# A change to a kernel

A Trainium2 kernel in Tile for eight cores. Each change is traced through the code before it is run; then its result is given, and at the end why.

## The inputs

From the reference program:

~~~python
kernel_name = 'mk_adj_resnorm_d4_adj_512_f62af0'
~~~

The reference program's inputs, by name, type and shape, before any split over the cores:

~~~text
x: bfloat16 [128, 64, 512]
adj: bfloat16 [128, 64, 64]
L0_gnn_Wv: bfloat16 [512, 512]
L0_gnn_bv: bfloat16 [512]
L0_gnn_aw: bfloat16 [1024, 1]
L0_gnn_ab: bfloat16 [1]
L0_gnn_Wk: bfloat16 [3, 512, 512]
L0_gnn_bk: bfloat16 [3, 512]
L1_gnn_W1: bfloat16 [512, 512]
L1_gnn_b1: bfloat16 [512]
L1_gnn_W2: bfloat16 [512, 512]
L1_gnn_b2: bfloat16 [512]
L1_gnn_W3: bfloat16 [512, 512]
L1_gnn_b3: bfloat16 [512]
L2_gnn_Wq_w: bfloat16 [512, 512]
L2_gnn_Wq_b: bfloat16 [512]
L2_gnn_Wk_w: bfloat16 [512, 512]
L2_gnn_Wk_b: bfloat16 [512]
L2_gnn_Wv_w: bfloat16 [512, 512]
L2_gnn_Wv_b: bfloat16 [512]
L3_gnn_W_qk: bfloat16 [128, 512]
L3_gnn_W_v: bfloat16 [512, 512]
~~~

## The kernel

This version passes the check below.

~~~python
from concourse import mybir
F32 = mybir.dt.float32
BF = mybir.dt.bfloat16
AF = mybir.ActivationFunctionType
OP = mybir.AluOpType
AX = mybir.AxisListType
ALL = ("core_a", "core_b", "hbm")
N_T = 8
G_T = 2
N_G = N_T // G_T
W_G = G_T * 128
def input_shard_spec():
    return {
        "x": (ALL, None, None),
        "adj": (ALL, None, None),
        "L2_gnn_Wq_w": (None, ("core_a", "core_b")),
        "L2_gnn_Wk_w": (None, "hbm"),
    }
def kernel(tc, ins, outs):
    nc = tc.nc
    out = outs[0]
    groups8 = [list(range(8))]
    V, S, P, T, SP = nc.vector, nc.scalar, nc.gpsimd, nc.tensor, nc.sync
    with (
        tc.sbuf_pool(name="wts", bufs=1) as wp,
        tc.sbuf_pool(name="act", bufs=2) as ap2,
        tc.sbuf_pool(name="tiles", bufs=4) as tp,
        tc.sbuf_pool(name="small", bufs=4) as sp,
        tc.psum_pool(name="big", bufs=6) as pb,
        tc.psum_pool(name="tiny", bufs=2) as pt,
    ):
        xrows = ins["x"].rearrange("g n d -> (g n) d")
        xT = [None] * N_G
        x_sb = [wp.tile([128, G_T, 512], BF, name=f"x_sb{g}") for g in range(N_G)]
        wk = [wp.tile([128, 4, 512], BF, name=f"wk{k}") for k in range(3)]
        early = wp.tile([128, 4096], BF, name="early", tag="sh0")
        wvT = early[:, 0:2048].rearrange("p (c o) -> p c o", c=4)
        wk_s = early[:, 2048:3072].rearrange("p (c o) -> p c o", c=4)
        wq_s = early[:, 3072:3584].rearrange("p (c o) -> p c o", c=4)
        w1 = wp.tile([128, 4, 512], BF, name="w1")
        w2 = wp.tile([128, 4, 512], BF, name="w2")
        w3 = wp.tile([128, 4, 512], BF, name="w3")
        wv2T = wp.tile([128, 4, 512], BF, name="wv2T")
        wqkT = wp.tile([128, 4, 128], BF, name="wqkT")
        wv3T = wp.tile([128, 4, 512], BF, name="wv3T")
        rows = wp.tile([12, 128], BF, name="rows")
        rows2 = wp.tile([12, 128], BF, name="rows2")
        a_c = wp.tile([128, N_T, 64], BF, name="a_c")
        early2 = wp.tile([128, 4096], BF, name="early2", tag="sh1")
        bk_b = early2[:, 0:1536].rearrange("p (k o) -> p k o", k=3)
        a_bd = early2[:, 1536:2560].rearrange("p (t n) -> p t n", t=N_T)
        bvrep = early2[:, 2560:3072].rearrange("p (c n) -> p c n", c=4)
        b3_b = wp.tile([128, 512], BF, name="b3_b")
        bv2_b = wp.tile([128, 512], BF, name="bv2_b")
        ab_b = wp.tile([128, 1], BF, name="ab_b")
        def wview(name):
            return ins[name].rearrange("(c p) o -> p c o", p=128)
        def wkview(k):
            return ins["L0_gnn_Wk"][k].rearrange("(c p) o -> p c o", p=128)
        def load_x(g):
            SP.dma_start(out=x_sb[g][:], in_=xrows[g * W_G : g * W_G + W_G, :].rearrange("(t p) d -> p t d", p=128))
        S.dma_start(out=rows[0:8, :], in_=ins["L0_gnn_aw"].rearrange("(s f) o -> s (f o)", f=128))
        load_x(0)
        S.dma_start(out=wk[2][:], in_=wkview(2))
        P.dma_start(out=rows[8:12, :], in_=ins["L0_gnn_bv"].rearrange("(s f) -> s f", f=128))
        load_x(1)
        SP.dma_start_transpose(out=wvT, in_=ins["L0_gnn_Wv"][:, :])
        P.dma_start(out=ab_b[:], in_=ins["L0_gnn_ab"][:].partition_broadcast(128))
        S.dma_start(out=a_c[:], in_=ins["adj"].rearrange("(t g) i j -> (g i) t j", g=2))
        load_x(2)
        load_x(3)
        for i, n in enumerate(["L1_gnn_b1", "L1_gnn_b2", "L2_gnn_Wq_b"]):
            P.dma_start(out=rows2[4 * i : 4 * i + 4, :], in_=ins[n].rearrange("(s f) -> s f", f=128))
        S.dma_start(out=wk[1][:], in_=wkview(1))
        SP.dma_start(out=wk[0][:], in_=wkview(0))
        SP.dma_start(out=bk_b, in_=ins["L0_gnn_bk"][:, :].partition_broadcast(128))
        SP.dma_start(out=w1[:], in_=wview("L1_gnn_W1"))
        SP.dma_start(out=b3_b[:], in_=ins["L1_gnn_b3"][:].partition_broadcast(128))
        SP.dma_start(out=w2[:], in_=wview("L1_gnn_W2"))
        SP.dma_start_transpose(out=wv2T[:], in_=ins["L2_gnn_Wv_w"][:, :])
        SP.dma_start_transpose(out=wqkT[:], in_=ins["L3_gnn_W_qk"][:, :])
        SP.dma_start_transpose(out=wv3T[:], in_=ins["L3_gnn_W_v"][:, :])
        SP.dma_start(out=wq_s, in_=wview("L2_gnn_Wq_w"))
        SP.dma_start(out=wk_s, in_=wview("L2_gnn_Wk_w"))
        SP.dma_start(out=w3[:], in_=wview("L1_gnn_W3"))
        SP.dma_start(out=bv2_b[:], in_=ins["L2_gnn_Wv_b"][:].partition_broadcast(128))
        ident = wp.tile([128, 128], BF, name="ident")
        identf = wp.tile([128, 128], F32, name="identf")
        ones = wp.tile([128, 128], BF, name="ones")
        mhalf = wp.tile([128, G_T], F32, name="mhalf")
        V.memset(ones[:], 1.0)
        P.affine_select(out=ident[:], in_=ones[:], pattern=[[-1, 128]], compare_op=OP.is_equal, fill=0.0, base=0, channel_multiplier=1)
        V.memset(mhalf[:], -0.5)
        V.tensor_copy(out=identf[:], in_=ident[:])
        t_bd = [wp.tile([128, 2 * G_T, 128], BF, name=f"t_bd{b}") for b in range(N_G // 2)]
        wt_bd = [wp.tile([128, G_T, 128], BF, name=f"wt_bd{g}") for g in range(N_G)]
        V.memset(a_bd, 0.0)
        for b in range(N_G // 2):
            V.memset(t_bd[b][:], 0.0)
        for g in range(N_G):
            V.memset(wt_bd[g][:], 0.0)
        cols = wp.tile([128, 12], BF, name="cols")
        colsf = wp.tile([128, 4], F32, name="colsf")
        cols2 = wp.tile([128, 12], BF, name="cols2")
        cols2f = wp.tile([128, 12], F32, name="cols2f")
        wva = wp.tile([128, 4, 2], BF, name="wva")
        cst = wp.tile([128, 1], F32, name="cst")
        def columns2():
            ps = pt.tile([128, 12], BF, name="tiny")
            T.transpose(ps[:], rows2[:], ident[0:12, 0:12])
            V.tensor_copy(out=cols2[:], in_=ps[:])
            V.tensor_copy(out=cols2f[:], in_=ps[:])
        def attention_vectors():
            ps = pt.tile([128, 12], BF, name="tiny")
            T.transpose(ps[:], rows[:], ident[0:12, 0:12])
            V.tensor_copy(out=cols[:], in_=ps[:])
            V.tensor_copy(out=colsf[:], in_=ps[:, 8:12])
            aw2 = cols[:, 0:8].rearrange("p (s c) -> p c s", s=2)
            for c in range(4):
                V.tensor_scalar(out=bvrep[:, c, :], in0=ones[:], scalar1=colsf[:, c : c + 1], scalar2=None, op0=OP.mult)
            wva_ps = pt.tile([128, 5, 2], F32, name="tiny")
            for ic in range(4):
                for c in range(4):
                    T.matmul(wva_ps[:, ic, :], lhsT=wvT[:, c, ic * 128 : ic * 128 + 128], rhs=aw2[:, c, :], start=c == 0, stop=c == 3)
            for c in range(4):
                T.matmul(wva_ps[:, 4, :], lhsT=bvrep[:, c, :], rhs=aw2[:, c, :], start=c == 0, stop=c == 3)
            V.tensor_copy(out=wva[:], in_=wva_ps[:, 0:4, :])
            V.tensor_reduce(out=cst[:], in_=wva_ps[:, 4, :], axis=AX.X, op=OP.add)
            V.tensor_tensor(out=cst[:], in0=cst[:], in1=ab_b[:], op=OP.add)
        for h in range(2):
            q = slice(64 * h, 64 * h + 64)
            P.tensor_copy(out=a_bd[q, :, q], in_=a_c[q, :, :])
        at_bd = wp.tile([128, N_T, 128], BF, name="at_bd")
        def adj_t():
            at_ps = pb.tile([128, N_T, 128], BF, name="big")
            for t in range(N_T):
                T.transpose(at_ps[:, t, :], a_bd[:, t, :], ident[:])
            V.tensor_copy(out=at_bd[:], in_=at_ps[:])
        bsum = wp.tile([128, 512], F32, name="bsum")
        P.tensor_tensor(out=bsum[:], in0=bk_b[:, 0, :], in1=bk_b[:, 1, :], op=OP.add)
        P.tensor_tensor(out=bsum[:], in0=bsum[:], in1=bk_b[:, 2, :], op=OP.add)
        def proj(ps, xt, k, w, first=True, last=True):
            for c in range(4):
                T.matmul(ps[:], lhsT=xt[:, c, k * 128 : k * 128 + 128], rhs=w[:, c, :], start=first and c == 0, stop=last and c == 3)
        def bank():
            return pb.tile([128, 512], F32, name="big")
        def keep(ps, name):
            t = tp.tile([128, 512], BF, name=name, tag="mid", bufs=10)
            S.copy(t[:], ps[:])
            return t
        def layernorm(rs, name):
            mv = sp.tile([128, G_T, 2], F32, name="mv")
            for k, r in enumerate(rs):
                st = sp.tile([128, 6], F32, name="st")
                V.bn_stats(out=st[:], in_=r[:])
                V.bn_aggr(out=mv[:, k, :], in_=st[:])
            rstd = sp.tile([128, G_T], F32, name="rstd")
            P.tensor_scalar(out=rstd[:], in0=mv[:, :, 1], scalar1=1e-5, scalar2=None, op0=OP.add)
            nb = sp.tile([128, 1], F32, name="nb")
            P.tensor_scalar(out=nb[:], in0=mv[:, 0, 0:1], scalar1=-1.0, scalar2=None, op0=OP.mult)
            P.tensor_tensor(out=rstd[:], in0=rstd[:], in1=mhalf[:], op=OP.pow)
            P.tensor_tensor(out=nb[:], in0=nb[:], in1=rstd[:, 0:1], op=OP.mult)
            ys = [tp.tile([128, 512], BF, name=name, tag="xr", bufs=16) for _ in rs]
            S.activation(ys[0][:], rs[0][:], AF.Identity, bias=nb[:], scale=rstd[:, 0:1])
            V.tensor_scalar(out=ys[1][:], in0=rs[1][:], scalar1=mv[:, 1, 0:1], scalar2=rstd[:, 1:2], op0=OP.subtract, op1=OP.mult)
            return ys
        def rtile():
            return tp.tile([128, 512], F32, name="r", bufs=6)
        def transposed(xs, name, eng, tag="fT", bufs=8):
            dst = ap2.tile([128, 4, W_G], BF, name=name, tag=tag, bufs=bufs)
            for k, x in enumerate(xs):
                ps = pt.tile([128, 4, 128], BF, name="tiny")
                for c in range(4):
                    T.transpose(ps[:, c, :], x[:, c * 128 : c * 128 + 128], ident[:])
                if eng is S:
                    S.copy(dst[:, :, k * 128 : k * 128 + 128], ps[:])
                else:
                    V.tensor_copy(out=dst[:, :, k * 128 : k * 128 + 128], in_=ps[:])
            return dst
        T_B = 2 * G_T
        tb = {}
        def transition_scores(b):
            s_ps = pt.tile([128, T_B, 2], F32, name="tiny")
            for k in range(T_B):
                for c in range(4):
                    T.matmul(s_ps[:, k, :], lhsT=xT[2 * b + k // G_T][:, c, k % G_T * 128 : k % G_T * 128 + 128], rhs=wva[:, c, :], start=c == 0, stop=c == 3)
            s_sb = sp.tile([128, T_B, 2], F32, name="s_sb", bufs=2)
            V.tensor_copy(out=s_sb[:], in_=s_ps[:])
            dj = sp.tile([128, T_B, 128], BF, name="dj", bufs=1)
            for k in range(T_B):
                if k % 2:
                    S.mul(dj[:, k, :], ident[:], s_sb[:, k, 0:1])
                else:
                    V.tensor_scalar(out=dj[:, k, :], in0=ident[:], scalar1=s_sb[:, k, 0:1], scalar2=None, op0=OP.mult)
            si = sp.tile([128, T_B], F32, name="si", bufs=2)
            V.tensor_scalar(out=si[:], in0=s_sb[:, :, 1], scalar1=cst[:], scalar2=None, op0=OP.add)
            tb[b] = dj, si
        def transition_softmax(b):
            dj, si = tb[b]
            e_ps = pb.tile([128, T_B, 128], F32, name="big")
            T.matmul(e_ps[:], lhsT=ones[:], rhs=dj[:], start=True, stop=True)
            e = sp.tile([128, T_B, 64], F32, name="eb", bufs=1)
            for h in range(2):
                q = slice(64 * h, 64 * h + 64)
                V.tensor_tensor(out=e[q, :, :], in0=e_ps[q, :, q], in1=si[q, :].unsqueeze(2).to_broadcast([64, T_B, 64]), op=OP.add)
            V.scalar_tensor_tensor(out=e[:], in0=e[:], scalar=0.2, in1=e[:], op0=OP.mult, op1=OP.max)
            S.activation(e[:], e[:], AF.Exp)
            V.tensor_tensor(out=e[:], in0=e[:], in1=a_c[:, b * T_B : b * T_B + T_B, :], op=OP.mult)
            rsum = sp.tile([128, T_B], F32, name="rsum", bufs=2)
            V.tensor_reduce(out=rsum[:], in_=e[:], axis=AX.X, op=OP.add)
            V.tensor_scalar(out=rsum[:], in0=rsum[:], scalar1=1e-12, scalar2=None, op0=OP.add)
            V.reciprocal(out=rsum[:], in_=rsum[:])
            for h in range(2):
                q = slice(64 * h, 64 * h + 64)
                V.tensor_tensor(out=t_bd[b][q, :, q], in0=e[q, :, :], in1=rsum[q, :].unsqueeze(2).to_broadcast([64, T_B, 64]), op=OP.mult)
        def transition_t(b):
            tt_ps = pt.tile([128, T_B, 128], BF, name="tiny")
            for k in range(T_B):
                T.transpose(tt_ps[:, k, :], t_bd[b][:, k, :], ident[:])
            tt = ap2.tile([128, T_B, 128], BF, name="tt", bufs=2)
            S.copy(tt[:], tt_ps[:])
            for g in range(2):
                tt_bd[2 * b + g] = tt[:, g * G_T : g * G_T + G_T, :]
        tt_bd = [None] * N_G
        KS = range(G_T)
        def l0_t(g):
            xT[g] = transposed([x_sb[g][:, k, :] for k in KS], "xT", V if g % 2 else S, "xT", N_G)
        u2, u1, x1 = {}, {}, {}
        def l0_u2(g, k):
            ps = bank()
            proj(ps, xT[g], k, wk[2])
            u2[g, k] = keep(ps, "u2")
        def l0_u1(g, k):
            ps = bank()
            proj(ps, xT[g], k, wk[1], last=False)
            T.matmul(ps[:], lhsT=tt_bd[g][:, k, :], rhs=u2[g, k][:], start=False, stop=True)
            u1[g, k] = keep(ps, "u1")
        def l0_h(g):
            rs = []
            for k in KS:
                ps = bank()
                proj(ps, xT[g], k, wk[0], last=False)
                T.matmul(ps[:], lhsT=tt_bd[g][:, k, :], rhs=u1[g, k][:], start=False, stop=True)
                h = rtile()
                V.tensor_tensor(out=h[:], in0=ps[:], in1=bsum[:], op=OP.add)
                V.scalar_tensor_tensor(out=h[:], in0=h[:], scalar=0.0, in1=x_sb[g][:, k, :], op0=OP.max, op1=OP.add)
                rs.append(h)
            x1[g] = layernorm(rs, "x1")
        zT, y1T, y2T, s2, s3, xb, x2 = ({} for _ in range(7))
        def feat(name):
            return ap2.tile([128, 4, W_G], BF, name=name, tag="fT", bufs=8)
        def biased(xs, row):
            res = []
            for x in xs:
                b = tp.tile([128, 512], F32, name="xb", bufs=6)
                P.tensor_tensor(out=b[:], in0=x[:], in1=row[:], op=OP.add)
                res.append(b)
            return res
        def l1_z(g):
            zT[g] = feat("zT")
            for k in KS:
                ps = pb.tile([128, 4, 128], F32, name="big")
                for c in range(4):
                    T.matmul(ps[:, c, :], lhsT=x1[g][k][:, c * 128 : c * 128 + 128], rhs=at_bd[:, g * G_T + k, :], start=True, stop=True)
                S.copy(zT[g][:, :, k * 128 : k * 128 + 128], ps[:])
            xb[g] = biased(x1[g], b3_b)
        def l1_y1(g):
            y1T[g] = feat("y1T")
            for o2 in range(2):
                ps = pb.tile([128, 2, W_G], F32, name="big")
                for o in range(2):
                    oc = 2 * o2 + o
                    for c in range(4):
                        T.matmul(ps[:, o, :], lhsT=w1[:, c, oc * 128 : oc * 128 + 128], rhs=zT[g][:, c, :], start=c == 0, stop=c == 3)
                for o in range(2):
                    oc = 2 * o2 + o
                    S.activation(y1T[g][:, oc, :], ps[:, o, :], AF.Relu, bias=cols2f[:, oc : oc + 1])
        def l1_s2(g, k):
            ps = bank()
            proj(ps, y1T[g], k, w2)
            s2[g, k] = keep(ps, "s2")
        def l1_y2(g):
            y2T[g] = feat("y2T")
            for o2 in range(2):
                ps = pb.tile([128, 2, W_G], F32, name="big")
                for o in range(2):
                    oc = 2 * o2 + o
                    for k in KS:
                        T.matmul(ps[:, o, k * 128 : k * 128 + 128], lhsT=s2[g, k][:, oc * 128 : oc * 128 + 128], rhs=at_bd[:, g * G_T + k, :], start=True, stop=True)
                for o in range(2):
                    oc = 2 * o2 + o
                    V.tensor_scalar(out=y2T[g][:, oc, :], in0=ps[:, o, :], scalar1=cols2f[:, 4 + oc : 5 + oc], scalar2=0.0, op0=OP.add, op1=OP.max)
        def l1_s3(g, k):
            ps = bank()
            proj(ps, y2T[g], k, w3)
            s3[g, k] = keep(ps, "s3")
        def l1_out(g):
            rs = []
            for k in KS:
                ps = bank()
                T.matmul(ps[:], lhsT=at_bd[:, g * G_T + k, :], rhs=s3[g, k][:], start=True, stop=True)
                r = rtile()
                V.tensor_tensor(out=r[:], in0=ps[:], in1=xb[g][k][:], op=OP.add)
                rs.append(r)
            x2[g] = layernorm(rs, "x2")
        x2T, pT, x3T, v2, x3, pr, v3 = ({} for _ in range(7))
        def l2_t(g):
            x2T[g] = transposed(x2[g], "x2T", V)
            xb[g] = biased(x2[g], bv2_b)
        ex = {}
        def l2_p(g):
            m_all, cvec = ex["m"]
            pT[g] = feat("pT")
            for o2 in range(2):
                ps = pb.tile([128, 2, W_G], F32, name="big")
                for o in range(2):
                    oc = 2 * o2 + o
                    for c in range(4):
                        T.matmul(ps[:, o, :], lhsT=m_all[:, 2 * c + oc // 2, (oc % 2) * 128 : (oc % 2) * 128 + 128], rhs=x2T[g][:, c, :], start=c == 0, stop=c == 3)
                for o in range(2):
                    oc = 2 * o2 + o
                    S.activation(pT[g][:, oc, :], ps[:, o, :], AF.Identity, bias=cvec[:, oc : oc + 1])
        def l2_s(g):
            ps = pb.tile([128, G_T, 128], F32, name="big")
            for k in KS:
                for c in range(4):
                    T.matmul(ps[:, k, :], lhsT=x2T[g][:, c, k * 128 : k * 128 + 128], rhs=pT[g][:, c, k * 128 : k * 128 + 128], start=c == 0, stop=c == 3)
            e = sp.tile([128, G_T, 64], F32, name="e", bufs=2)
            for h in range(2):
                q = slice(64 * h, 64 * h + 64)
                S.activation(e[q, :, :], ps[q, :, q], AF.Exp)
                V.tensor_tensor(out=wt_bd[g][q, :, q], in0=e[q, :, :], in1=at_bd[q, g * G_T : g * G_T + G_T, q], op=OP.mult)
        def l2_v(g, k):
            ps = bank()
            proj(ps, x2T[g], k, wv2T)
            v2[g, k] = keep(ps, "v2")
        def l2_o(g):
            den = pt.tile([128, G_T], F32, name="tiny")
            for k in KS:
                T.matmul(den[:, k : k + 1], lhsT=wt_bd[g][:, k, :], rhs=ones[:, 0:1], start=True, stop=True)
            rden = sp.tile([128, G_T], F32, name="rden")
            V.reciprocal(out=rden[:], in_=den[:])
            rs = []
            for k in KS:
                ps = bank()
                T.matmul(ps[:], lhsT=wt_bd[g][:, k, :], rhs=v2[g, k][:], start=True, stop=True)
                r = rtile()
                V.scalar_tensor_tensor(out=r[:], in0=ps[:], scalar=rden[:, k : k + 1], in1=xb[g][k][:], op0=OP.mult, op1=OP.add)
                rs.append(r)
            x3[g] = layernorm(rs, "x3")
        def l3_t(g):
            x3T[g] = transposed(x3[g], "x3T", S)
        l3 = {}
        def l3_qk(g):
            qk = pb.tile([128, G_T, 128], F32, name="big")
            for k in KS:
                for c in range(4):
                    T.matmul(qk[:, k, :], lhsT=x3T[g][:, c, k * 128 : k * 128 + 128], rhs=wqkT[:, c, :], start=c == 0, stop=c == 3)
            kk = sp.tile([128, G_T, 64], BF, name="kk", bufs=2)
            qq = sp.tile([128, G_T, 64], F32, name="qq", bufs=2)
            V.tensor_copy(out=kk[:], in_=qk[:, :, 64:128])
            S.mul(qq[:], qk[:, :, 0:64], 0.125)
            l3[g] = qq, kk
        def l3_ak(g):
            qq, kk = l3[g]
            ak = pt.tile([128, G_T, 64], F32, name="tiny")
            for k in KS:
                T.matmul(ak[:, k, :], lhsT=at_bd[:, g * G_T + k, :], rhs=kk[:, k, :], start=True, stop=True)
            V.tensor_tensor(out=qq[:], in0=qq[:], in1=ak[:], op=OP.mult)
            w = sp.tile([128, G_T], F32, name="w")
            V.tensor_reduce(out=w[:], in_=qq[:], axis=AX.X, op=OP.add)
            l3[g] = w
        def l3_sm(g):
            wT = pt.tile([G_T, 128], F32, name="tiny")
            T.transpose(wT[:], l3[g][:], identf[:])
            mx = sp.tile([G_T, 2], F32, name="mx")
            wv = wT[:].rearrange("k (g n) -> k g n", g=2)
            V.tensor_reduce(out=mx[:], in_=wv, axis=AX.X, op=OP.max)
            ew = sp.tile([G_T, 2, 64], F32, name="ew")
            V.tensor_tensor(out=ew[:], in0=wv, in1=mx[:].unsqueeze(2).to_broadcast([G_T, 2, 64]), op=OP.subtract)
            S.activation(ew[:], ew[:], AF.Exp)
            sm = sp.tile([G_T, 2], F32, name="sm")
            V.tensor_reduce(out=sm[:], in_=ew[:], axis=AX.X, op=OP.add)
            V.reciprocal(out=sm[:], in_=sm[:])
            V.tensor_tensor(out=ew[:], in0=ew[:], in1=sm[:].unsqueeze(2).to_broadcast([G_T, 2, 64]), op=OP.mult)
            l3[g] = ew
        def l3_p(g):
            p_ps = pt.tile([128, G_T], F32, name="tiny")
            T.transpose(p_ps[:], l3[g][:].rearrange("k g n -> k (g n)"), identf[0:G_T, 0:G_T])
            pr[g] = sp.tile([128, G_T], F32, name="pr")
            V.tensor_copy(out=pr[g][:], in_=p_ps[:])
        every = []
        orows = out.rearrange("(r t g) n d -> t (g n) r d", r=8, t=N_T)
        def l3_v(g, k):
            v3[g, k] = bank()
            proj(v3[g, k], x3T[g], k, wv3T)
        def l3_o(g):
            rs = []
            for k in KS:
                r = rtile()
                V.scalar_tensor_tensor(out=r[:], in0=v3[g, k][:], scalar=pr[g][:, k : k + 1], in1=x3[g][k][:], op0=OP.mult, op1=OP.add)
                rs.append(r)
            for k, o in enumerate(layernorm(rs, "o")):
                t = g * G_T + k
                cc = ex["cc"]
                inc = cc.remote_dma_broadcast_einops(every[t][:], o[:], remote_sem=cc.sems[t], repeat="R p f -> S p R f")
                cc.wait_inc(cc.sems[t], inc, acquire=[every[t][:]])
                SP.dma_start(out=orows[t], in_=every[t][:])
        def exchange_m():
            m_mine = wp.tile([128, 260], BF, name="m_mine")
            m_all = wp.tile([128, 8, 260], BF, name="m_all")
            for i, w in enumerate((wvT, wv2T, wqkT, wv3T)):
                P.tensor_copy(out=m_all[:, i, 0:1], in_=w[:, 3, 127:128])
            m_ps = pb.tile([128, 256], F32, name="big")
            for c in range(4):
                T.matmul(m_ps[:], lhsT=wq_s[:, c, :], rhs=wk_s[:, c, :], start=c == 0, stop=c == 3)
            S.copy(m_mine[:, 0:256], m_ps[:])
            c_ps = pt.tile([128, 2], F32, name="tiny")
            for h in range(2):
                for c in range(4):
                    T.matmul(c_ps[:, h : h + 1], lhsT=wk_s[:, c, h * 128 : h * 128 + 128], rhs=cols2[:, 8 + c : 9 + c], start=c == 0, stop=c == 3)
            V.tensor_copy(out=m_mine[:, 256:258], in_=c_ps[:])
            V.tensor_tensor(out=m_mine[:, 258:260], in0=c_ps[:], in1=m_mine[:, 256:258], op=OP.subtract)
            with tc.collective(replica_groups=groups8, shared_outs=[m_all[:]], sems=1) as cc:
                inc = cc.remote_dma_broadcast_einops(m_all[:], m_mine[:], remote_sem=cc.sems[0], repeat="R p f -> S p R f")
                cc.wait_inc(cc.sems[0], inc, acquire=[m_all[:]])
            cvec = wp.tile([128, 2, 2], F32, name="cvec")
            P.tensor_tensor(out=cvec[:], in0=m_all[:, 0:2, 256:258], in1=m_all[:, 0:2, 258:260], op=OP.add)
            ex["m"] = m_all, cvec[:].rearrange("p a b -> p (a b)")
        pair = lambda f: lambda g: [f(g, k) for k in KS]
        u2_, u1_, s2_, s3_, v_, v3_ = map(pair, (l0_u2, l0_u1, l1_s2, l1_s3, l2_v, l3_v))
        order = [
            (l0_t, 0), (u2_, 0), (l0_t, 1), (attention_vectors,), (transition_scores, 0), (u2_, 1), (transition_softmax, 0),
            (l0_t, 2), (u2_, 2), (l0_t, 3), (transition_scores, 1), (transition_t, 0), (u1_, 0), (transition_softmax, 1), (u2_, 3), (l0_h, 0),
            (u1_, 1), (transition_t, 1), (l0_h, 1), (u1_, 2), (adj_t,), (columns2,), (u1_, 3),
            (l1_z, 0), (l1_y1, 0), (l0_h, 2), (l1_z, 1), (s2_, 0), (l1_y1, 1), (l0_h, 3), (exchange_m,),
            (l1_y2, 0), (l1_z, 2), (s2_, 1), (s3_, 0), (l1_y1, 2), (l1_y2, 1), (l1_out, 0), (l1_z, 3),
            (s2_, 2), (s3_, 1), (l2_t, 0), (l2_p, 0), (l1_y2, 2), (l1_out, 1), (l1_y1, 3), (v_, 0),
            (l2_s, 0), (s3_, 2), (l2_t, 1), (l2_o, 0), (s2_, 3), (l2_p, 1), (l1_out, 2), (l1_y2, 3),
            (v_, 1), (l2_s, 1), (l3_t, 0), (s3_, 3), (l3_qk, 0), (l2_o, 1), (l2_t, 2), (l3_ak, 0), (l2_p, 2), (l3_sm, 0), (v3_, 0), (l3_p, 0), (l3_o, 0),
            (l1_out, 3), (v_, 2), (l2_s, 2), (l3_t, 1), (l3_qk, 1), (l2_o, 2), (l2_t, 3), (l3_ak, 1), (l2_p, 3), (l3_sm, 1), (v3_, 1), (l3_p, 1), (l3_o, 1),
            (v_, 3), (l2_s, 3), (l3_t, 2), (l3_qk, 2), (l2_o, 3), (l3_ak, 2), (v3_, 2), (l3_sm, 2), (l3_p, 2), (l3_o, 2),
            (l3_t, 3), (l3_qk, 3), (l3_ak, 3), (v3_, 3), (l3_sm, 3), (l3_p, 3), (l3_o, 3),
        ]
        split = next(i for i, e in enumerate(order) if e[0] is l3_t)
        with tc.manual_schedule(engines={mybir.EngineType.PE}):
            for fn, *args in order[:split]:
                fn(*args)
        every += [wp.tile([128, 8, 512], BF, name=f"every{t}", tag=f"sh{t}" if t < 2 else f"every{t}") for t in range(N_T)]
        with tc.collective(replica_groups=groups8, shared_outs=[e[:] for e in every], sems=N_T) as cc:
            ex["cc"] = cc
            with tc.manual_schedule(engines={mybir.EngineType.PE}):
                for fn, *args in order[split:]:
                    fn(*args)
~~~

## The check

Each version is built for the chip and then run in the instruction-level simulator with its race detector on. The run must end, and the outputs must be finite and agree with the reference within bounds. A version can fail by a data race, a semaphore race, a deadlock, NaN or inf, wrong values, a read of memory that it has not written, or a refusal by the build. The simulator fills memory that was never written with NaN and refuses most reads of bytes that still belong to an earlier tile. Tile gives a tile its slot at its first write; tiles of one tag take their slots in the order in which the code first writes them, while other ready work may be reordered; a deadlock over slots is found when the kernel is built.

## Change 1, to the kernel above

~~~diff
--- before.py
+++ after.py
@@ -1,4 +1,5 @@
 from concourse import mybir
+from concourse.libnrt import PhysicalAddress, get_dma_mask_from_physical, logical_to_physical_core_id
 F32 = mybir.dt.float32
 BF = mybir.dt.bfloat16
 AF = mybir.ActivationFunctionType
@@ -16,6 +17,12 @@
         "L2_gnn_Wq_w": (None, ("core_a", "core_b")),
         "L2_gnn_Wk_w": (None, "hbm"),
     }
+def to_rank0(arm):
+    first = arm.logical - arm.logical % 8
+    phys = [logical_to_physical_core_id(first + r, arm.node_id_4, trn_type="TRN2") for r in range(8)]
+    masks = [get_dma_mask_from_physical(p, phys[0]) for p in phys]
+    assert phys[arm.logical % 8] == arm.pa.phys
+    return arm.logical % 8, PhysicalAddress.from_phys(phys[0]), masks
 def kernel(tc, ins, outs):
     nc = tc.nc
     out = outs[0]
@@ -33,7 +40,7 @@
         xT = [None] * N_G
         x_sb = [wp.tile([128, G_T, 512], BF, name=f"x_sb{g}") for g in range(N_G)]
         wk = [wp.tile([128, 4, 512], BF, name=f"wk{k}") for k in range(3)]
-        early = wp.tile([128, 4096], BF, name="early", tag="sh0")
+        early = wp.tile([128, 3584], BF, name="early", tag="sh0")
         wvT = early[:, 0:2048].rearrange("p (c o) -> p c o", c=4)
         wk_s = early[:, 2048:3072].rearrange("p (c o) -> p c o", c=4)
         wq_s = early[:, 3072:3584].rearrange("p (c o) -> p c o", c=4)
@@ -46,7 +53,7 @@
         rows = wp.tile([12, 128], BF, name="rows")
         rows2 = wp.tile([12, 128], BF, name="rows2")
         a_c = wp.tile([128, N_T, 64], BF, name="a_c")
-        early2 = wp.tile([128, 4096], BF, name="early2", tag="sh1")
+        early2 = wp.tile([128, 3584], BF, name="early2", tag="sh1")
         bk_b = early2[:, 0:1536].rearrange("p (k o) -> p k o", k=3)
         a_bd = early2[:, 1536:2560].rearrange("p (t n) -> p t n", t=N_T)
         bvrep = early2[:, 2560:3072].rearrange("p (c n) -> p c n", c=4)
@@ -400,12 +407,21 @@
                 r = rtile()
                 V.scalar_tensor_tensor(out=r[:], in0=v3[g, k][:], scalar=pr[g][:, k : k + 1], in1=x3[g][k][:], op0=OP.mult, op1=OP.add)
                 rs.append(r)
-            for k, o in enumerate(layernorm(rs, "o")):
-                t = g * G_T + k
-                cc = ex["cc"]
-                inc = cc.remote_dma_broadcast_einops(every[t][:], o[:], remote_sem=cc.sems[t], repeat="R p f -> S p R f")
-                cc.wait_inc(cc.sems[t], inc, acquire=[every[t][:]])
-                SP.dma_start(out=orows[t], in_=every[t][:])
+            os = layernorm(rs, "o")
+            cc = ex["cc"]
+            ts = [g * G_T + k for k in KS]
+            for arm in tc.SwitchCoreId([mybir.EngineType.Pool, mybir.EngineType.SP], n=256):
+                r, dst, masks = to_rank0(arm)
+                if r:
+                    for t, o in zip(ts, os):
+                        cc.remote_dma(every[t][:, r - 1, :], o[:], remote_sem=cc.sems[t], pid=dst.pnc, routing_id=dst.rid, dma_engine_mask=masks[r])
+                    continue
+                if g == 0:
+                    cc.wait_entry_barrier(synchronizes=[every[t][:] for t in ts])
+                for t, o in zip(ts, os):
+                    cc.wait_inc(cc.sems[t], sum(m.bit_count() for m in masks[1:]), acquire=[every[t][:]])
+                    SP.dma_start(out=orows[t][:, 0, :], in_=o[:])
+                    SP.dma_start(out=orows[t][:, 1:8, :], in_=every[t][:])
         def exchange_m():
             m_mine = wp.tile([128, 260], BF, name="m_mine")
             m_all = wp.tile([128, 8, 260], BF, name="m_all")
@@ -446,7 +462,7 @@
         with tc.manual_schedule(engines={mybir.EngineType.PE}):
             for fn, *args in order[:split]:
                 fn(*args)
-        every += [wp.tile([128, 8, 512], BF, name=f"every{t}", tag=f"sh{t}" if t < 2 else f"every{t}") for t in range(N_T)]
+        every += [wp.tile([128, 7, 512], BF, name=f"every{t}", tag=f"sh{t}" if t < 2 else f"every{t}") for t in range(N_T)]
         with tc.collective(replica_groups=groups8, shared_outs=[e[:] for e in every], sems=N_T) as cc:
             ex["cc"] = cc
             with tc.manual_schedule(engines={mybir.EngineType.PE}):
~~~

### Trace

1. Hunks in order.
   - Import: `PhysicalAddress`, `get_dma_mask_from_physical` and `logical_to_physical_core_id`.
   - `to_rank0(arm)`: Python arithmetic giving rank, rank 0's address and eight engine masks.
   - `early` and `early2`: 4096 to 3584 columns, tags `sh0` and `sh1`.
   - `l3_o`: the broadcast, wait and store per tile become a per-core switch on Pool and SP. Ranks 1 to 7 send `o` into rank 0's `every[t][:, r - 1, :]`; rank 0 waits on `cc.sems[t]` and stores twice into `orows[t]`.
   - `every`: [128, 8, 512] to [128, 7, 512].

2. Shrunk early tiles. The last view of `early` is `early[:, 3072:3584]`, ending exactly at 3584. In `early2`, `bvrep` ends at 3072. No view runs past its tile. The `wvT` view keeps [128, 4, 512], so the transposing DMA has the same destination shape. In bytes, 3584 × 2 = 7168 per partition.

3. Slot sharing. `every[0]` and `every[1]` use `tag=f"sh{t}"` and need 7 × 512 × 2 = 7168 bytes, which equals the shrunk early tiles. The other six drop from 8192 to 7168. SBUF use falls by 8 × 1024 bytes per partition, so space is not at risk.

4. Slice arithmetic. Rank 1 writes slice 0, rank 4 slice 3, rank 7 slice 6. All seven slices are filled and none is written twice. Each destination is [128, 512] BF, and `o` is [128, 512] BF from `layernorm`. No write is out of bounds.

5. Stores by rank 0. `orows` is `t (g n) r d`, so `orows[t]` is [128, 8, 512]. `orows[t][:, 0, :]` takes the core's own `o`, and `orows[t][:, 1:8, :]` takes the seven slices. Slice r − 1 lands at row block r, so rank order is kept. The two DRAM ranges are disjoint, so their completion order does not matter. For g = 0, `ts` is [0, 1]; for g = 2, [4, 5]; for g = 3, [6, 7]. Every block of `out` on rank 0 is written once.

6. Semaphore count. Does rank 0 wait for the right total? Each tile has its own semaphore, `cc.sems[t]`, so tile 0's arrivals cannot satisfy tile 1's wait. Sender r passes `dma_engine_mask=masks[r]`, and rank 0 waits for `sum(m.bit_count() for m in masks[1:])`. The Trainium skill's DMA page says that each participating engine's last descriptor is a strongly ordered +1, landing after that engine's data. Seven senders with b_r engines each give the sum of b_r, at most 112 if each mask has 16 bits. Rank 0 itself sends nothing, and `masks[0]` is left out. Both sides compute masks from the same `phys` list through `first = arm.logical - arm.logical % 8`. The wait needs the full sum, so a partial set of engines cannot satisfy it. Whether `remote_dma` pads a mask of fewer engines is not shown; the explicit mask and bit count agree on their face.

7. Entry hazard. Can a sender write rank 0's `every[0]` while rank 0 still reads `wvT` or `wk_s` from those bytes? The arrays are `shared_outs` of the collective, whose ready signals peers wait for. In the old code each rank sent and so used that barrier through its own send. Now rank 0 sends nothing, and the added `cc.wait_entry_barrier(synchronizes=[every[t][:] for t in ts])` supplies its matching wait. It is done once, at `g == 0`, for tiles 0 and 1, which are exactly the two with reused `sh0` and `sh1` slots. Tiles 2 to 7 have fresh tags, with no earlier occupant to overwrite. The handling of the barrier inside `remote_dma` is not printed, so only the pairing can be checked.

8. Source lifetime. The sender reads `o`, tag `xr`, 16 buffers, while other engines go on. Tile records the DMA as a reader of `o`, and the slot's release depends on it. On rank 0 the reader is the SP store. Each arm names the same tiles.

9. Deadlock. Rank 0's Pool or SP may stall in g = 0's arm until all peers have sent tile 0. Pool also serves later layer norms on rank 0, so rank 0 is delayed. Do peers wait on rank 0 in turn? Their arms contain sends only, apart from entry readiness, and rank 0 signals readiness when it enters. The m exchange precedes this collective, and `l2_p` for group 3 uses `m_all` already gathered. Peers reach `l3_o` for all four groups without further data from rank 0. No cycle appears. In rank 0's arm the barrier precedes `wait_inc`, and the stores follow the wait, so there is no inversion.

10. Legality. `SwitchCoreId` covers Pool and SP; the stores are on SP, and nothing in an arm touches PSUM or casts. The `continue` leaves the sender's arm before any rank 0 work. The assertion on `arm.pa.phys` is a consistency check. `n=256` makes many arms, but each is short. The internals of the helper functions are not shown.

11. Outputs of ranks 1 to 7. Those ranks no longer store to `out`. Would that be seen as unwritten memory? If every rank's copy were compared, NaN would appear. The printed check says "the outputs" without naming ranks, and no output layout line is printed. Building the complete output on rank 0, row blocks 0 to 7, fits a result taken from one core. This stays the main uncertainty and cannot be settled from the printed lines.

12. Weighing. Shapes, slots, counts and row order agree. The riskiest new access is the remote write into `every[0]` over old `early` bytes, closed by the collective's entry readiness. The remaining doubt is whether ranks 1 to 7 must also hold `out`; if so, NaN would come first. The forecast is a pass, with moderate confidence.

Verdict before the run: it passes the check (chance of passing: 64 in 100).

### Result

The version passed the check.

## Why change 1 passed

A near version read memory that it had not written, or went out of bounds:

~~~text
concourse.bass_interp.WorkerFailure: Worker process crashed during simulation: 6 (exit code 1), 7 (exit code 1), 8 (exit code 1)
Worker 6 raised RuntimeError: Attempt to read data for sbuf tensor every0_1236 (id: 201) accessed memory that's potentially conflicting with
- early_119 (line 43, id: 13)
(The other workers' errors are in this exception's `raised`, and on stderr.)
~~~

From that version to this one:

~~~diff
--- before.py
+++ after.py
@@ -410,18 +410,17 @@
             os = layernorm(rs, "o")
             cc = ex["cc"]
-            for arm in tc.SwitchCoreId([mybir.EngineType.Pool], n=256):
+            ts = [g * G_T + k for k in KS]
+            for arm in tc.SwitchCoreId([mybir.EngineType.Pool, mybir.EngineType.SP], n=256):
                 r, dst, masks = to_rank0(arm)
-                if r == 0:
-                    cc.wait_entry_barrier(synchronizes=[every[g * G_T + k][:] for k in KS])
-                for k, o in enumerate(os):
-                    t = g * G_T + k
-                    if r:
+                if r:
+                    for t, o in zip(ts, os):
                         cc.remote_dma(every[t][:, r - 1, :], o[:], remote_sem=cc.sems[t], pid=dst.pnc, routing_id=dst.rid, dma_engine_mask=masks[r])
-                    else:
-                        cc.wait_inc(cc.sems[t], sum(m.bit_count() for m in masks[1:]), acquire=[every[t][:]])
-            for k, o in enumerate(os):
-                t = g * G_T + k
-                SP.dma_start(out=orows[t][:, 0, :], in_=o[:])
-                SP.dma_start(out=orows[t][:, 1:8, :], in_=every[t][:])
+                    continue
+                if g == 0:
+                    cc.wait_entry_barrier(synchronizes=[every[t][:] for t in ts])
+                for t, o in zip(ts, os):
+                    cc.wait_inc(cc.sems[t], sum(m.bit_count() for m in masks[1:]), acquire=[every[t][:]])
+                    SP.dma_start(out=orows[t][:, 0, :], in_=o[:])
+                    SP.dma_start(out=orows[t][:, 1:8, :], in_=every[t][:])
         def exchange_m():
             m_mine = wp.tile([128, 260], BF, name="m_mine")
~~~

The place most likely to break was the read of `every[t]` on ranks 1 to 7. Those cores only send, so nothing ever writes their own `every` tiles. In this version the reading store, `SP.dma_start(out=orows[t][:, 1:8, :], in_=every[t][:])`, stands after `continue` in the rank 0 arm, with SP added to the switch. Only rank 0 reads, and it reads after `cc.wait_inc(..., acquire=[every[t][:]])`, which makes the read wait for the full count. By then the seven slices have landed.

In the near version the switch covered Pool alone and both stores stood after it, so every core ran them. A read after the join waits for the largest count over the arms, and the join pads the other arms up to it, so a sender's wait was met with nothing landed in its own `every[t]`. Worker 6's message names `every0_1236` against `early_119`: a read of `every[0]` where the bytes still belonged to `early` under tag `sh0`. Workers 7 and 8 crashed too; their errors are not printed, likely the same. The rule is the message's and the check's: the simulator refuses most reads of bytes that still belong to an earlier tile.

The passing kernel before the change read `every[t]` on all cores safely because the broadcast filled all eight slices on each of them. On rank 0, this version names the tiles that reuse the `sh0` and `sh1` bytes in `cc.wait_entry_barrier(synchronizes=...)` at `g == 0`; what that call does is not printed. The near version made the call for every group, and the message does not concern that difference.

On a chip. No chip run of this version is shown, and a pass in the simulator leaves that open.

The trace in hindsight. Steps 4 to 6, with step 10's "The `continue` leaves the sender's arm", decided it, though no step asked whether a sender reads its own unwritten `every`.

Step 9 is false for Pool in "Pool or SP may stall in g = 0's arm until all peers have sent", and so in the delay it draws from Pool's later layer norms: `cc.wait_inc` executes nothing by default, and the later accesses to `every[t]` wait, here the second SP store. For SP the step is right. The conclusion of no cycle stands.

Step 7's barrier inside `remote_dma`, step 6's question whether a mask is padded and step 10's helpers rest on lines not printed. The pass settles step 11's doubt: ranks 1 to 7 need not store `out` for this check. The totals come from mask bit counts, whose values are not printed.

To carry over. When a broadcast becomes a gather to one core, check that every read of the gathered buffer sits in the receiving core's arm, on an engine the switch covers, since the senders' copies are never written.
